# A change to a kernel

A Trainium2 kernel in raw Bass. Each change is traced through the code before it is run; then its result is given, and at the end why.

## The inputs

From the reference program:

~~~python
kernel_name = 'mk_seq_postln_d1_jaxref_r4_e3fa3f'
~~~

The reference program's inputs, by name, type and shape:

~~~text
L0_attn_x: float32 [4, 1024, 256]
L0_attn_w_wave: float32 [256, 24]
L0_attn_b_wave: float32 [24]
L0_attn_w_query: float32 [256, 128]
L0_attn_b_query: float32 [128]
L0_attn_key_weight: float32 [16]
L0_attn_w_se1: float32 [256, 64]
L0_attn_b_se1: float32 [64]
L0_attn_w_se2: float32 [64, 256]
L0_attn_b_se2: float32 [256]
L0_attn_w_out: float32 [256, 256]
L0_ffn_ln1_w: float32 [256]
L0_ffn_ln1_b: float32 [256]
L0_ffn_w_qkv: float32 [256, 768]
L0_ffn_w_proj: float32 [256, 256]
L0_ffn_ln2_w: float32 [256]
L0_ffn_ln2_b: float32 [256]
L0_ffn_gate_w: float32 [256, 8]
L0_ffn_gate_b: float32 [8]
L0_ffn_w1: float32 [8, 256, 1024]
L0_ffn_w2: float32 [8, 1024, 256]
~~~

## The kernel

This version passes the check below. Parts that the changes do not touch are left out, as marked.

~~~python
import concourse.bass as bass
from concourse import mybir
from contextlib import ExitStack
F32 = mybir.dt.float32
F32R = mybir.dt.float32r
BF16 = mybir.dt.bfloat16
I32 = mybir.dt.int32
U16 = mybir.dt.uint16
ALU = mybir.AluOpType
ACT = mybir.ActivationFunctionType
AX = mybir.AxisListType
P = 128
B, L, C = 4, 1024, 256
TOKENS = B * L
TILES = TOKENS // P
BT = L // P
KC = C // P
WH, POS, REACH = 8, 16, 16
WINDOWS = 17 * P + 4 * 2 * 16
# ... lines 20 to 22 left out
SE = C // 4
H, DK = 16, 16
E, HID = 8, 1024
MT = TILES + E - 1
# ... lines 27 to 30 left out
    def __init__(self, eng, sem, base=0):
        self.eng, self.sem, self.base, self.n = eng, sem, base, 0
# ... lines 33 to 36 left out
    def wait(self, n=None):
# ... lines 38 to 41 left out
def build(nc, io, dr):
    with ExitStack() as top:
        sems = {}
        def sem(name):
            assert name not in sems
            sems[name] = top.enter_context(nc.semaphore(name))
            return sems[name]
        def sb(ctx, name, shape, dt=F32):
            return ctx.enter_context(nc.sbuf_tensor(name, shape, dt))
# ... lines 51 to 56 left out
        opening = Opening(sem, lambda *a: sb(top, *a))
        with ExitStack() as wave:
# ... lines 59 to 62 left out
            weights = sb(wave, "ws_A", [P, WH // 2, WINDOWS])
# ... lines 64 to 71 left out
        w_in = sem("experts_in")
# ... lines 73 to 84 left out
        expert, at = sb(top, "expert", [MT, 1], I32), sb(top, "tile_row", [MT, 1], I32)
# ... lines 86 to 92 left out
class Grid:
    NK = REACH + 1
    FAR = 100
    EDGE = 16
# ... lines 97 to 189 left out
def project_waves(nc, sem, sb, ps, io, ident, identb, grid):
# ... lines 191 to 201 left out
    w_in, rows_in, x_in = sem("wave_w_in"), sem("wave_rows_in"), [sem(f"wave_x_in{i}") for i in range(2)]
# ... lines 203 to 214 left out
    with nc.Block() as block:
# ... lines 216 to 257 left out
        def _(a):
# ... lines 259 to 263 left out
            def evacuate(b):
# ... lines 265 to 268 left out
                nc.scalar.copy(xT[b % 2][:, 1, :], pT[:, 1, :]).then_inc(evac, 1)
            def activate(b):
# ... lines 271 to 274 left out
                nc.scalar.activation(act[:], pre[:], ACT.Silu).then_inc(silued, 1)
            def squash(b):
                a.wait_ge(silued, b + 1)
                at = tanhs[:, b * BT:(b + 1) * BT, :, :]
                nc.scalar.activation(at[:, :, 0:3:2, :], act4[:, :, 0:3:2, :], ACT.Tanh, scale=0.5).then_inc(tanhed, 1)
                nc.scalar.activation(at[:, :, 1, :], act4[:, :, 1, :], ACT.Tanh).then_inc(tanhed, 1)
# ... lines 281 to 294 left out
        def _(pe):
# ... lines 296 to 322 left out
            pe.wait_ge(w_in, 2 * 16)
# ... lines 324 to 333 left out
        def _(dve):
            v = nc.vector
            def bias_add(b):
# ... lines 337 to 339 left out
                v.tensor_tensor(pre[:].rearrange("p (s t) n -> p s t n", t=2), pW3,
                                bias[:].unsqueeze(1).unsqueeze(1).to_broadcast([P, BT // 2, 2, NW]),
                                ALU.add).then_inc(biased, 1)
# ... lines 343 to 385 left out
def wave_sampling(nc, sem, sb, ps, io, dr, ident, identb, par, A, grid, gates, later, later_in, opening):
    MAGIC = 1.5 * 2.0 ** 23
    NEAR, EDGE = 2, Grid.EDGE
# ... lines 389 to 416 left out
    with ExitStack() as ctx:
# ... lines 418 to 465 left out
        with nc.Block() as block, nc.allow_non_contiguous_dma(reason="per-channel vectors"):
            @block.sync
            def _(sp):
# ... lines 469 to 480 left out
                def open_gate():
# ... lines 482 to 484 left out
                    for i in range(2):
                        sp.dma_start(opening.oT[:, i, :, :], dr["outT"].rearrange("(k p) n -> p k n", p=P)[:, :, i * (G * P):(i + 1) * (G * P)]).then_inc(opening.o_in[i], 16)
                    sp.wait_ge(ready, READY0 + (2 * B - 1) * (WH * G))
                    sp.dma_start(opening.xc, io["L0_attn_x"].rearrange("b l c -> (b l) c")[0:G * P, :].rearrange("(t p) c -> p t c", p=P)).then_inc(opening.x_in, 16)
# ... lines 489 to 506 left out
            def _(pool):
# ... lines 508 to 510 left out
                def unit(n, g):
                    pool.wait_ge(full, FULL0 + (n - 1) * UCH + NCH)
                    for r in range(G):
                        pool.wait_ge(kstep, KSTEP0 + (n * G + r + 1) * KSTEPS)
                        nc.gpsimd.tensor_tensor(HE[:, r, :, :, :], edges(HB[:], [0, QUAD], g, r), none, ALU.add).then_inc(hit_edge, 1)
                    for q in range(2):
                        pool.wait_ge(full, FULL0 + (n - 1) * UCH + NCH * (1 + QUAD * (q + 1)))
                        for r in range(G):
                            pool.wait_ge(ready, READY0 + (n * WH + QUAD * q + QUAD - 1) * G + r + 1)
                            nc.gpsimd.tensor_tensor(AE[q][:, r, :, :, :], edges(A[:], [WTOT, QUAD], g, r), none, ALU.add).then_inc(edge, 1)
# ... lines 521 to 526 left out
            def _(a):
                a.sem_inc(ready, READY0)
                a.sem_inc(acc_out, OUT0)
                def locate(n, g, r):
                    t = slice(n * G + r, n * G + r + 1)
                    a.wait_ge(rounded, n * G + r + 1)
                    nc.scalar.activation(raw[r % 2][:, 0:width[g][r]], mrows(g, r), ACT.Identity,
                                         bias=par["mid"][:, t], scale=par["invf"][:, t]).then_inc(raw_ready, 1)
                def place(n, g, r):
                    w, t = width[g][r], slice(n * G + r, n * G + r + 1)
                    a.wait_ge(rounded, ROUNDED0 + n * G + r + 1)
                    nc.scalar.activation(pos[r % 2][:, 0:w], step[r % 2][:, 0:w], ACT.Identity,
                                         bias=par["lpos"][:, t], scale=par["freq"][:, t]).then_inc(placed, 1)
                def exps(n, g, h):
# ... lines 541 to 543 left out
                    for r in range(G):
# ... lines 545 to 547 left out
                        nc.scalar.activation(A[:, h % QUAD, cols(g, r)], KB[g][:, cols(g, r)], ACT.Exp,
                                             bias=par["beta"][:, t, h], scale=par["alpha"][:, t, h]).then_inc(ready, 1)
                def drain(n, hq):
                    a.wait_ge(mm, MM0 + n * 2 + hq + 1)
                    a.wait_ge(ot_out[hq], n * 16)
                    nc.scalar.copy(ot[hq][:], acc[hq][:]).then_inc(acc_out, 1)
# ... lines 554 to 566 left out
                def nearest(u):
                    t, b = grid.half(u), slice(u * B // 2, (u + 1) * B // 2)
                    a.wait_ge(sums, u * SUMS + TURNED)
                    nc.scalar.copy(amT[:, b.start * P:b.stop * P], acc[0][:, b.start * P:b.stop * P]).then_inc(powers, 1)
                    a.wait_ge(ranges, grid.event(u + 1, grid.SPACED))
                    nc.scalar.activation(P_[:, u, 0, :, :], am[:, b, 1, :], ACT.Exp, scale=-1.0).then_inc(powers, 1)
                    nc.scalar.activation(env[:, t, :], grid.reach[:, t, :], ACT.Exp, scale=-1.0).then_inc(powers, 1)
# ... lines 574 to 602 left out
                a.wait_ge(opening.se1, 1)
                nc.scalar.activation(opening.s1, squeezed, ACT.Silu, bias=gates[4][:, 0:1]).then_inc(opening.silu1, 1)
                a.wait_ge(opening.half, 1)
                a.wait_ge(opening.se2, opening.EXCITES)
                for k in range(KC):
                    nc.scalar.activation(opening.th[:, k, :].rearrange("p (h n) -> p h n", h=2), excited[:, :, k, :], ACT.Tanh,
                                         bias=opening.hb2[:, k:k + 1], scale=0.5).then_inc(opening.tanhed, 1)
                drain(2 * B - 1, 1)
            @block.vector
            def _(dve):
# ... lines 613 to 616 left out
                def steps(n, g, r, link):
                    w, k = width[g][r], n * G + r
                    t, u = slice(n * G + r, n * G + r + 1), r % 2
                    if link == 0:
                        dve.wait_ge(raw_ready, k + 1)
                        v.tensor_scalar(step[u][:, 0:w], raw[u][:, 0:w], MAGIC, MAGIC, ALU.add, ALU.subtract).then_inc(whole, 1)
# ... lines 623 to 629 left out
                    elif link == LATER:
                        dve.wait_ge(placed, k + 1)
                        v.scalar_tensor_tensor(out=pos[u][:, 0:w], in0=pos[u][:, 0:w], scalar=par["phase"][:, t],
                                               in1=mrows(g, r), op0=ALU.add, op1=ALU.subtract).then_inc(kstep, 1)
# ... lines 634 to 698 left out
                v.scalar_tensor_tensor(out=par["beta"][:].rearrange("p (b t) h -> p b (t h)", t=BT), in0=am[:, :, 1, :], scalar=-1.0, in1=lnD,
                                       op0=ALU.mult, op1=ALU.subtract).then_inc(ranges, 1)
# ... lines 701 to 706 left out
                v.tensor_scalar(opening.hb2[:], gates[5][:], 0.5, None, ALU.mult).then_inc(opening.half, 1)
                dve.wait_ge(opening.tanhed, KC)
                dve.wait_ge(opening.o_in[0], 16)
                v.scalar_tensor_tensor(out=opening.gated, in0=opening.th, scalar=1.0, in1=opening.oT[:, 0, :, :],
                                       op0=ALU.add, op1=ALU.mult).then_inc(opening.gate, 1)
            @block.tensor
            def _(pe):
                pe.sem_inc(full, FULL0)
                pe.sem_inc(mm, MM0)
                def turn(n, g, h, c):
# ... lines 717 to 728 left out
                    for s in m:
                        to = slice((s - m[0]) * P, (s - m[0] + 1) * P)
                        if s < NS:
                            j, r = slots[g][s]
                            at = off[g][r] + EDGE + (j - near(g, r)[0]) * P
# ... lines 734 to 742 left out
                def products(n, g, hq, i):
                    at = n // 2 % 2
                    order = [j for j in range(BT) if any(jj == j for jj, _ in slots[g])]
                    if i == 0:
                        pe.wait_ge(free, FREE0 + n * UCH + NCH * (1 + QUAD * (hq + 1)))
                        pe.wait_ge(acc_out, OUT0 + (n - 1) * 2 + hq + 1)
                        for r in range(G):
                            for h4 in range(QUAD):
                                nc.tensor.matmul(acc[hq][h4 * WD:(h4 + 1) * WD, r * P:(r + 1) * P],
                                                 xe[at][:, G * g + r, QUAD * hq + h4, :],
# ... lines 753 to 757 left out
                    for h4 in range(QUAD):
                        h = QUAD * hq + h4
                        last = nc.tensor.matmul(acc[hq][h4 * WD:(h4 + 1) * WD, rs[0] * P:(rs[-1] + 1) * P],
                                                xb[at][:, j, h * WD:(h + 1) * WD],
# ... lines 762 to 809 left out
                pe.wait_ge(opening.o_in[0], 16)
                pe.wait_ge(free, 2 * B * UCH + 1)
                for k in range(KC):
                    for h in range(2):
                        last = nc.tensor.matmul(squeezed[h * SE:(h + 1) * SE, :], gates[0][:, k, :],
                                                opening.oT[:, 0, k, h * opening.HALF:(h + 1) * opening.HALF], start=(k == 0), stop=(k == KC - 1))
                last.then_inc(opening.se1, 1)
                for i in range(2):
                    products(2 * B - 1, 1, 1, i)
                pe.wait_ge(opening.silu1, 1)
                pe.wait_ge(free, 2 * B * UCH + 2)
                for k in range(KC):
                    for h in range(2):
                        nc.tensor.matmul(excited[:, h, k, :], gates[1][h * SE:(h + 1) * SE, k, :], opening.s1[h * SE:(h + 1) * SE, :],
                                         start=True, stop=True).then_inc(opening.se2, 1)
                for i in range(2, NJ):
                    products(2 * B - 1, 1, 1, i)
class Opening:
    T = 4
    N = T * P
    HALF = N // 2
    EXCITES = 2 * KC
    def __init__(self, sem, sb):
        x, xe, steps, hits = sb("lent_x", [P, 2048]), sb("lent_xe", [P, 2048]), sb("lent_steps", [P, WINDOWS // 2]), sb("lent_hits", [P, 21 * P // 2])
        self.x, self.xe = x[:].rearrange("p (t c) -> p t c", t=BT), xe[:].rearrange("p (t h d) -> p t h d", t=BT, h=WH)
        self.steps, self.hits = steps[:].bitcast(BF16), hits[:].bitcast(BF16).rearrange("p (s l) -> p s l", l=P)
        self.oT = x[:].rearrange("p (o k n) -> p o k n", o=2, k=KC)
# ... lines 837 to 842 stand in the diff
        self.se1, self.silu1, self.se2, self.tanhed, self.gate = (sem("gp_" + n) for n in ("se1", "silu1", "se2", "tanh", "gated"))
        self.out_stored = [sem(f"ws_ot_out{i}") for i in range(2)]
class First:
    RING = 4
    def __init__(self, sem, first_in, first_loaded, weights, x2):
        (self.yT, self.y0), (self.first_in, self.y_in, self.y0_in) = first_in, first_loaded
        self.wp, self.x2 = weights[0], x2
        self.outed, self.added = (sem("pg_" + n) for n in ("projected", "added"))
        self.T = self.y0[0].shape[1]
# ... lines 852 to 855 left out
    def load_y0(self, eng, y0, i, first, tiles):
        eng.dma_start(self.y0[i % 2][:, 0:tiles, :], y0[first * P:(first + tiles) * P, :].rearrange("(t p) c -> p t c", p=P)).then_inc(self.y0_in[i % 2], 16)
# ... lines 858 to 862 left out
class Outputs:
    PARTS = 4
    QUARTER = L // 4
# ... lines 866 to 889 left out
    def store(self, sp, w):
        b, pair = w // (H // 2), w % (H // 2)
        sp.wait_ge(self.yd, w + 1)
        for h in range(2):
            rows = self.yT[(2 * pair + h) * DK:(2 * pair + h + 1) * DK, b * L:(b + 1) * L].rearrange("d (p c j) -> d p c j", p=2, c=2)
            for c in range(2):
                at = (2 * h + c) * 2 * DK
                sp.dma_start(rows[:, :, c, :], self.oe[w % 2][at:at + DK, :].rearrange("d (p j) -> d p j", p=2)).then_inc(self.y_out[w % 2], 16)
    def stored(self, eng, b):
        for sem in self.y_out:
            eng.wait_ge(sem, (b + 1) * (H // 4) * self.MOVES)
class Scores:
    STACK = [(0, 0), (0, 1), (1, 0)]
    BASE = 64
    ROWS = DK * len(STACK)
    FULL = ROWS + 2
    RING = 4
    PIECES = 2 * BT
    MAXIMA = 2 * PIECES
    TOPS = 3
    TURN = 8
    Q = 32
# ... lines 912 to 916 left out
    def load(self, eng, u, of_q, of_k):
        for h in range(2):
            for n, (pq, pk) in enumerate(self.STACK):
                at = slice(h * self.BASE + n * DK, h * self.BASE + (n + 1) * DK)
                eng.dma_start(self.qst[u][at, :].bitcast(F32), of_q(pq, h)).then_inc(self.ld[u], 16)
                eng.dma_start(self.kst[u][at, :].bitcast(F32), of_k(pk, h)).then_inc(self.ld[u], 16)
    def tops(self, dve, w):
        u = w % 2
        c = Chain(dve, self.split, w * self.TOPS)
        hi, lo = (self.top2[u][:, n * self.PIECES:(n + 1) * self.PIECES] for n in range(2))
        c.link(dve.tensor_tensor(self.top_[:], self.mx[u][:, :, 0], self.mx[u][:, :, 1], ALU.max))
        c.link(dve.tensor_scalar(hi, self.top_[:], -1.0, None, ALU.mult))
        c.link(dve.scalar_tensor_tensor(out=lo, in0=self.top_[:], scalar=-1.0, in1=hi.bitcast(F32), op0=ALU.mult, op1=ALU.subtract))
        dve.transpose(self.turned[u][:], self.top2[u][:].bitcast(F32)).then_inc(self.topT, 1)
    def store_top(self, eng, w):
# ... lines 932 to 934 left out
        for h in range(2):
            at = h * self.BASE + self.ROWS
            eng.dma_start(self.qst[w % self.RING][at:at + 2, :].bitcast(F32),
                          self.tops_d[w, :, :, :].rearrange("(n h t) i j -> h n (t i j)", n=2, h=2)[h]).then_inc(self.rows_in, 16)
def attention_buffers(sem, sb, tops_d):
# ... lines 940 to 943 left out
    a.mx, a.top_ = [sb(f"at_mx{i}", [P, a.PIECES, 2]) for i in range(2)], sb("at_top", [P, a.PIECES])
    a.top2, a.turned = [sb(f"at_top2{i}", [P, a.Q], F32R) for i in range(2)], [sb(f"at_topT{i}", [P, a.Q]) for i in range(2)]
    a.ld = [sem(f"at_load{i}") for i in range(a.RING)]
    a.y0_out, a.v_out, a.split_out = sem("gp_y_out"), sem("gp_v_out"), [sem(f"gp_split_out{i}") for i in range(4)]
    a.one_rows, a.red, a.mxmm, a.topT, a.split = (sem("at_" + n) for n in ("ones", "reduced", "maxima", "topT", "top_split"))
    a.top_out, a.rows_in = sem("at_top_out"), sem("at_top_rows")
    a.tops_d = tops_d
# ... lines 951 to 983 stand in the diff
    LATE = [pM[:], pO[:, 0:2, :].rearrange("p t c -> p (t c)"), pO[:, 2:4, :].rearrange("p t c -> p (t c)")]
    AHEAD = 2
    FIRST = CHUNKS - att.MAXIMA // 8
    pQ = [ps(f"gp_pQ{i}", [P, N]) for i in range(3)]
    o_in, x_in = opening.o_in, opening.x_in
    se1, silu1, se2, tanhed, gate = opening.se1, opening.silu1, opening.se2, opening.tanhed, opening.gate
# ... lines 990 to 1000 stand in the diff
        chunk(0, None, True)
        chunk(1, 0, True)
        for i in range(2, CHUNKS - 1):
            chunk(i, i - 1, True)
        chunk(CHUNKS - 1, CHUNKS - 2, False)
    with nc.Block() as block, nc.allow_non_contiguous_dma(reason="per-channel vectors"):
        @block.sync
        def _(sp):
            def load_sums(i):
                sp.wait_ge(se1, i)
                for stored in opening.out_stored:
                    sp.wait_ge(stored, 16 * (i + 1))
                sp.dma_start(oT[:, bass.ds(i % 2, 1), :, :].rearrange("p o k n -> p (o k) n"), oT_d[:, :, bass.ds(i * N, N)]).then_inc(o_in[i % 2], 16)
            def load_x(i):
                sp.wait_ge(added, i)
                sp.dma_start(xc, tokens(x_d, i)).then_inc(x_in, 16)
            def store_split(c, q):
                sp.wait_ge(lo, c * 4 + q + 1)
                dst = dr["qs"] if q < 2 else dr["ks"]
                sp.dma_start(dst.rearrange("s (k p) n -> k p s n", p=P)[q % 2, :, :, bass.ds(c * N, N)],
                             split[q][:].bitcast(F32)).then_inc(s_out[q], 16)
            def store_v(c):
                sp.wait_ge(vd, c * 2 + 2)
                sp.dma_start(tokens(dr["v"], c), vb[:].rearrange("p t h d -> p t (h d)")).then_inc(v_out, 16)
            def load_scores(u):
                done = L // N * 16
# ... lines 1027 to 1035 left out
            def chunk(i, prev):
                if i + 1 < CHUNKS:
                    load_x(i + 1)
                if i + 2 < CHUNKS:
                    load_sums(i + 2)
                if FIRST - 1 <= i < FIRST - 1 + AHEAD:
                    load_scores(i - (FIRST - 1))
                if prev is not None:
                    for q in range(3):
                        store_split(prev, q)
                sp.wait_ge(y0d, i * T + T)
                sp.dma_start(tokens(dr["y0"], i), y0[:]).then_inc(y_out, 16)
# ... lines 1048 to 1053 stand in the diff
                chunk(i, i - 1)
            att.store_top(sp, 0)
            for q in range(4):
                store_split(CHUNKS - 1, q)
            store_v(CHUNKS - 1)
        @block.scalar
        def _(a):
            def gate_in(i):
                a.wait_ge(se1, i + 1)
                if i:
                    a.wait_ge(se2, i * EXCITES)
                nc.scalar.activation(s1, p1, ACT.Silu, bias=bse1[:, 0:1]).then_inc(silu1, 1)
            def gate_out(i):
                if i:
                    a.wait_ge(gate, i)
                for k in range(KC):
                    a.wait_ge(se2, i * EXCITES + EXCITES)
# ... lines 1071 to 1083 stand in the diff
                a.activation(split[q][:, 0, :], pQ[q % 3][:], ACT.Copy, scale=DK ** -0.5 if q < 2 else 1.0).then_inc(hi, 1)
            def values(c, q):
                a.wait_ge(part, c * PARTS + q + 1)
                a.wait_ge(v_out, c * 16)
                if c == 0:
                    a.wait_ge(ones, 3)
                a.copy(vb[:, 2 * (q - 4):2 * (q - 4) + 2, :, 0:DK],
                       pQ[q % 3][:].rearrange("p (t h d) -> p t h d", t=2, h=H)).then_inc(vd, 1)
            def chunk(i, prev, more):
                output(i)
                if prev is not None:
# ... lines 1095 to 1100 stand in the diff
                if more:
                    gate_out(i + 1)
                if prev is not None:
                    top(prev, 3)
                    values(prev, 4)
                    values(prev, 5)
                z(i)
            ahead(a, chunk)
            for q in range(4):
                top(CHUNKS - 1, q)
            nc.scalar.activation(warm[:], hb2[:, 0:1], ACT.Exp)
            for q in range(4, 6):
                values(CHUNKS - 1, q)
        @block.vector
        def _(dve):
            v = nc.vector
            def low(c, q):
# ... lines 1118 to 1123 stand in the diff
                    dve.wait_ge(outed, i)
                v.scalar_tensor_tensor(out=gated, in0=th, scalar=1.0,
                                       in1=oT[:, bass.ds(i % 2, 1), :, :].rearrange("p o k n -> p (o k) n"), op0=ALU.add,
                                       op1=ALU.mult).then_inc(gate, 1)
            def peak(n):
                w, m = n // att.MAXIMA, n % att.MAXIMA
                nt, kh, h = m // 4, m // 2 % 2, m % 2
                dve.wait_ge(att.mxmm, n + 1)
                v.reduce_max(att.mx[w][:, h * BT + nt, kh:kh + 1], LATE[n % 3] if w else pM[:], AX.X).then_inc(att.red, 1)
            def peaks(i, first, last):
                if i >= FIRST:
# ... lines 1135 to 1144 stand in the diff
                dve.wait_ge(stats, i * T + T)
                v.tensor_copy(seen[:], st[:, T - 1, 0:1])
                for t in range(T):
                    v.bn_aggr(mv[:, t, :], st[:, t, :]).then_inc(aggred, 1)
                peaks(i, 2, 3)
                if prev is not None:
                    low(prev, 0)
                peaks(i, 3, 4)
                if prev is not None:
# ... lines 1154 to 1157 left out
                for t in range(T):
                    v.tensor_scalar(y0[:, t, :], res[:, t, :], mv[:, t, 0:1], rs[:, t:t + 1],
                                    ALU.subtract, ALU.mult).then_inc(y0d, 1)
                peaks(i, 4, 5)
                dve.wait_ge(inv, i * INV + INV)
                for t in range(T):
                    dve.wait_ge(y0d, i * T + t + 1)
                    v.tensor_scalar(n1[:, t, :], y0[:, t, :], rs2[:, t:t + 1], None, ALU.mult).then_inc(n1d, 1)
                peaks(i, 5, 6)
                if prev is not None:
                    low(prev, 2)
# ... lines 1169 to 1178 stand in the diff
            peak(att.MAXIMA + 1)
            n = att.MAXIMA + 2
            for q in range(PARTS):
                if q < 4:
                    low(CHUNKS - 1, q)
                for _ in range(LAST[q]):
                    peak(n)
                    n += 1
        @block.gpsimd
        def _(pool):
# ... lines 1189 to 1198 left out
            def chunk(i):
# ... lines 1200 to 1202 left out
                c.link(g.tensor_tensor(ve[:], mv[:, :, 1], eps[:], ALU.add))
                c.link(g.tensor_tensor(rs[:], ve[:], power[:], ALU.pow))
                c.link(g.tensor_tensor(vn[:], mv[:, :, 1], rs[:], ALU.mult))
                c.link(g.tensor_tensor(ve[:], vn[:], rs[:], ALU.mult))
                c.link(g.tensor_tensor(vn[:], ve[:], eps[:], ALU.add))
                c.link(g.tensor_tensor(rs2[:], vn[:], power[:], ALU.pow))
            one_rows(0)
# ... lines 1210 to 1216 stand in the diff
            for i in range(1, CHUNKS):
                chunk(i)
        @block.tensor
# ... lines 1220 to 1241 stand in the diff
                if i:
                    pe.wait_ge(silu1, i)
                if i >= 2:
                    pe.wait_ge(zd, (i - 1) * KC)
                for k in range(KC):
                    for h in range(2):
                        last = nc.tensor.matmul(pA[h * SE:(h + 1) * SE, 0, 0:HALF], wse1[:, k, :],
                                                oT[:, bass.ds(i % 2, 1), k, h * HALF:(h + 1) * HALF], start=(k == 0), stop=(k == KC - 1))
                last.then_inc(se1, 1)
            def excite(i):
                pe.wait_ge(silu1, i + 1)
                if i:
                    pe.wait_ge(silu3, i)
                for k in range(KC):
                    for h in range(2):
                        nc.tensor.matmul(pE[:, h, k, :], wse2[h * SE:(h + 1) * SE, k, :],
                                         s1[h * SE:(h + 1) * SE, :], start=True, stop=True).then_inc(se2, 1)
            def peak(n):
# ... lines 1260 to 1263 left out
                if w:
                    pe.wait_ge(silu3, CHUNKS)
# ... lines 1266 to 1269 left out
                nc.tensor.matmul(LATE[n % 3] if w else pM[:], att.rows(att.qst[w], h, att.ROWS)[:, nt * P:(nt + 1) * P],
                                 att.rows(att.kst[w], h, att.ROWS)[:, kh * N:(kh + 1) * N], start=True, stop=True).then_inc(att.mxmm, 1)
# ... lines 1272 to 1274 left out
            def chunk(i, prev, more):
                pe.wait_ge(gate, i + 1)
                if prev is not None:
                    pe.wait_ge(silu3, i)
                for t in range(T):
                    if t == T // 2:
                        peaks(i, 0)
                    for k in range(KC):
                        last = nc.tensor.matmul(pO[:, t, :], gated[:, k, t * P:(t + 1) * P], wout[:, k, :],
# ... lines 1284 to 1286 left out
                if prev is not None:
# ... lines 1288 to 1291 left out
                if prev is not None:
# ... lines 1293 to 1298 left out
                if prev is not None:
# ... lines 1300 to 1303 left out
                for t in range(T):
                    pe.wait_ge(n1d, i * T + t + 1)
                    for k in range(KC):
                        last = nc.tensor.transpose(pA[:, k, t * P:(t + 1) * P], n1[:, t, k * P:(k + 1) * P], ident[:])
# ... lines 1308 to 1313 left out
            for q in range(PARTS):
                parts(CHUNKS - 1, q)
# ... lines 1316 to 1318 left out
def attention(nc, sem, sb, ps, io, dr, ident, w2, w_in, later, later_in, first, outputs, att, pads_sent):
    UNITS = B * H // 2
    ROWS, FULL, RING, LOADS = att.ROWS, att.FULL, att.RING, att.LOADS
    HALF, QUARTER = L // 2, outputs.QUARTER
    CHUNKS = TOKENS // HALF
# ... lines 1324 to 1334 left out
    pt = sb("at_p", [P, BUFS, 2, HALF])
    pst = [ps(f"at_pst{i}", [P, HALF]) for i in range(BANKS)]
    pmx = [ps(f"at_pmx{i}", [P, 2, HALF]) for i in range(SLOTS)]
    padrow, padded = sb("at_padrow", [P, ROW]), sem("at_padded")
    pacc = ps("at_pacc", [P, HALF])
    scored, exped, pv = (sem("at_" + n) for n in ("scored", "exp", "pv"))
    paired, taken = sem("at_paired"), sem("at_slot_taken")
    pO = [pmx[n][:].rearrange("p x n -> p (x n)").rearrange("p (t c) -> p t c", c=C) for n in range(2)]
    with nc.Block() as block, nc.allow_non_contiguous_dma(reason="per-channel vectors"):
# ... lines 1344 to 1349 left out
        def _(sp):
            def load(w):
                b, pair, u = w // (H // 2), w % (H // 2), w % RING
                if pair in (0, 2):
                    for done in [att.v_out] + att.split_out:
                        sp.wait_ge(done, 16 * (L // HALF) * (b + 1))
# ... lines 1356 to 1360 left out
            def load_w2(w):
                i, q, hc = w // RING, w % RING // 2, HID // P // 2
                sp.dma_start(w2[:, q * hc:(q + 1) * hc, i:i + 1, :],
                             io["L0_ffn_w2"][i:i + 1, q * hc * P:(q + 1) * hc * P, :].rearrange("e (t p) n -> p t e n", p=P)).then_inc(w_in, 16)
# ... lines 1365 to 1391 left out
            sp.wait_ge(att.y0_out, 16 * CHUNKS)
            sp.wait_ge(w_in, 16 * 2 * E)
# ... lines 1394 to 1410 left out
        def _(a):
            def out(w, p):
# ... lines 1413 to 1415 left out
                at = p * QUARTER
                a.copy(oe[w % 2][:, at:at + QUARTER], pacc[:, at:at + QUARTER]).then_inc(oed, 1)
            a.wait_ge(att.y0_out, 16 * CHUNKS)
# ... lines 1419 to 1431 left out
        def _(dve):
# ... lines 1433 to 1451 left out
            ins.then_inc(first.added, 1)
        @block.tensor
        def _(pe):
# ... lines 1455 to 1464 left out
            def scores(n, h):
# ... lines 1466 to 1469 left out
                nc.tensor.matmul(pst[k % BANKS][:], att.rows(kst[u], h, FULL)[:, t * P:(t + 1) * P],
                                 att.rows(qst[u], h, FULL)[:, p * HALF:(p + 1) * HALF], start=True, stop=True).then_inc(scored, 1)
            def values(n):
# ... lines 1473 to 1477 left out
                for h in range(2):
                    for c in range(2):
                        at = (2 * h + c) * 2 * DK
# ... lines 1481 to 1510 left out
def projection_weights(sb, io):
    Q = 32
    wp, gw, gb = sb("pg_wproj", [P, KC, C]), sb("pg_gw", [P, KC, Q]), sb("pg_gb", [P, E])
    ln_w, ln_b = sb("pg_lnw", [P, KC]), sb("pg_lnb", [P, KC])
    loads = [(wp[:], io["L0_ffn_w_proj"].rearrange("(k p) n -> p k n", p=P)),
# ... lines 1516 to 1520 left out
def project_and_route(nc, sem, sb, ps, io, dr, ident, weights, w_in, expert, at, first, outputs, first_rows, rows_in, w1, w1_in, x2, pads_sent):
    SIZES = [4] * (TILES // 4 - 1) + [2, 2]
    FIRST = [sum(SIZES[:i]) for i in range(len(SIZES) + 1)]
    CHUNKS = len(SIZES)
    UNITS = B * H // 2
    T = max(SIZES)
    N = T * P
    INV = 2
    wp, gw, gb, ln_w, ln_b = weights
    yT = first.yT
    y0 = first.y0
    zT = sb("pg_zT", [P, KC, N])
    RING = 4
    rows = [sb(f"pg_rows{i}", [P, T, ROW]) for i in range(RING)]
    Q = 32
# ... lines 1536 to 1541 left out
    tiles, start, hop, ends = (sb("pg_" + n, [MT, E]) for n in ("tiles", "start", "hop", "ends"))
# ... lines 1543 to 1545 left out
    st, mv, seen = sb("pg_st", [P, T, 6]), sb("pg_mv", [P, T, 2]), sb("pg_seen", [P, 1])
    eps, root, rs, shift = sb("pg_eps", [P, 1]), *(sb("pg_" + n, [P, T]) for n in ("root", "rs", "shift"))
    pO, pN, pG = [ps(f"pg_pO{i}", [P, T, C]) for i in range(2)], ps("pg_pN", [P, KC, N]), ps("pg_pG", [P, T * Q])
# ... lines 1549 to 1555 left out
    outed, added = first.outed, first.added
    stats, aggred, rooted, inv, n2d, nT, zd, gated = (sem("pg_" + n) for n in (
# ... lines 1558 to 1560 left out
    WAITS = 16 * (len(weights) + Q // E - 1)
# ... lines 1562 to 1568 left out
    with nc.Block() as block, nc.allow_non_contiguous_dma(reason="per-channel vectors"):
# ... lines 1570 to 1636 left out
        def _(a):
            a.wait_ge(w_in, WAITS)
            def scale(i):
# ... lines 1640 to 1642 left out
                for k in range(KC):
                    a.activation(zT[:, k, 0:SIZES[i] * P], pN[:, k, 0:SIZES[i] * P], ACT.Identity, bias=ln_b[:, k:k + 1],
                                 scale=ln_w[:, k:k + 1]).then_inc(zd, 1)
            def deviation(i):
# ... lines 1647 to 1650 left out
                a.activation(root[:, 0:SIZES[i]], mv[:, 0:SIZES[i], 1], ACT.Sqrt, bias=eps[:, 0:1]).then_inc(rooted, 1)
            def normalise(i):
# ... lines 1653 to 1656 left out
                for t in range(SIZES[i]):
                    a.activation(rows[i % RING][:, t, 0:C], x2[i % 2][:, t, :], ACT.Identity, bias=shift[:, t:t + 1],
                                 scale=rs[:, t:t + 1]).then_inc(n2d, 1)
# ... lines 1660 to 1667 left out
        def _(dve):
            v = nc.vector
            dve.wait_ge(w_in, WAITS)
# ... lines 1671 to 1697 left out
            def add(i):
# ... lines 1699 to 1704 left out
                v.tensor_tensor(x2[i % 2][:, 0:n, :], pO[i % 2][:, 0:n, :], y0[i % 2][:, 0:n, :], ALU.add).then_inc(added, 1)
            def spread(i):
                n = SIZES[i]
                dve.wait_ge(added, i + 1)
                for t in range(n):
                    v.bn_stats(st[:, t, :], x2[i % 2][:, t, :]).then_inc(stats, 1)
# ... lines 1711 to 1714 left out
                for t in range(n):
                    v.bn_aggr(mv[:, t, :], st[:, t, :]).then_inc(aggred, 1)
            def invert(i):
# ... lines 1718 to 1723 left out
                v.scalar_tensor_tensor(out=shift[:, 0:n], in0=mv[:, 0:n, 0], scalar=-1.0, in1=rs[:, 0:n], op0=ALU.mult, op1=ALU.mult).then_inc(inv, 1)
            def keep(i):
# ... lines 1726 to 1728 left out
                v.tensor_tensor(rows[i % RING][:, 0:n, C:2 * C], x2[i % 2][:, 0:n, :], y0[i % 2][:, 0:n, :], ALU.add).then_inc(summed, 1)
# ... lines 1730 to 1744 left out
            dve.wait_ge(placed, CHUNKS)
# ... lines 1746 to 1763 left out
            v.tensor_scalar(expert[:], exf[:], 1.0, None, ALU.subtract).then_inc(table, 1)
            v.scalar_tensor_tensor(out=at[:], in0=atf[:], scalar=js128[:], in1=lastf[:], op0=ALU.add, op1=ALU.min).then_inc(table, 1)
            assert c.n + 2 == TABLE
        @block.tensor
        def _(pe):
            pe.wait_ge(w_in, WAITS)
            def project(i):
                first.loaded(pe, i)
                if i >= 2:
                    pe.wait_ge(added, i - 1)
# ... lines 1774 to 1778 left out
            def turn_n(i):
                if i:
                    pe.wait_ge(zd, i * KC)
# ... lines 1782 to 1799 left out
            def gate(i):
                pe.wait_ge(zd, i * KC + KC)
# ... lines 1802 to 1822 left out
def experts(nc, sem, sb, ps, io, dr, ident, w2, weights, expert, at, row, row_in, w1, w1_in):
    HC = HID // P
    ln_w, ln_b = weights[3:5]
    ROWS, WBUFS, OUTS = len(row), len(w1), 4
    xo = [sb(f"ex_out{i}", [P, C]) for i in range(OUTS)]
    x, st, mv, seen = sb("ex_x", [P, C]), sb("ex_st", [P, 6]), sb("ex_mv", [P, 2]), sb("ex_seen", [P, 1])
    eps, power, ve, rs = (sb("ex_" + n, [P, 1]) for n in ("eps", "power", "ve", "rs"))
    zr, zT = ([sb(f"ex_{n}{i}", [P, KC, P]) for i in range(2)] for n in ("zr", "zT"))
    Q = 32
# ... lines 1832 to 1834 left out
    turned, zd, up, gelu, down, added = (sem("ex_" + n) for n in ("turned", "zT", "up", "gelu", "down", "added"))
# ... lines 1836 to 1979 left out
def kernel(**inputs):
# ... lines 1981 to 1984 left out
    arrays, io = {}, {}
    for name in _INS:
        a = _np.ascontiguousarray(inputs[name])
        arrays[f"in_{name}"] = a
        io[name] = nc.dram_tensor(f"in_{name}", list(a.shape), mybir.dt.from_np(a.dtype), kind="ExternalInput").ap()
    io["out"] = nc.dram_tensor("out_0", [B, L, C], F32, kind="ExternalOutput").ap()
# ... lines 1991 to 1994 left out
~~~

## The check

Each version is built for the chip and then run in the instruction-level simulator with its race detector on. The run must end, and the outputs must be finite and agree with the reference within bounds. A version can fail by a data race, a semaphore race, a deadlock, NaN or inf, wrong values, a read of memory that it has not written, or a refusal by the build. The simulator fills memory that was never written with NaN and refuses most reads of bytes that still belong to an earlier tile. The race detector takes semaphore waits and drains, with what follows from them, as order. Queue order serves between TensorE's matmuls and transposes, except in the row-tile case below; on another engine it does not order a compute instruction's write after an earlier compute instruction's read, whatever the distance. It also counts as data races, when nothing orders them, two engines on one PSUM bank and 32-partition quadrant, reads included; two matmuls from different row tiles of one tiling mode into one bank and quadrant; and two Pool instructions in which different Q7 cores both read or both write the same 16 partitions, the cores being counted from each operand's start partition. A wait on an engine's compute instruction covers its earlier compute instructions. Most reads of SBUF or PSUM bytes last written under another tensor's name are refused, padding included.

## Change 1, to the kernel above

~~~diff
--- before.py
+++ after.py
@@ -837,6 +837,9 @@
         self.th, self.gated = (xe[:, i * KC * self.N:(i + 1) * KC * self.N].rearrange("p (k n) -> p k n", k=KC) for i in range(2))
         self.xc, self.s1 = steps[:, 0:self.T * C].rearrange("p (t c) -> p t c", c=C), hits[:, 0:self.HALF]
         self.yT = [a[:, at:at + KC * self.N].rearrange("p (k n) -> p k n", k=KC) for a, at in ((xe, 0), (xe, KC * self.N), (steps, 0), (hits, 0))]
+        self.zT = hits[:, self.HALF:self.HALF + KC * self.N].rearrange("p (k n) -> p k n", k=KC)
+        at = self.HALF + KC * self.N
+        self.st, self.mv = (hits[:, at + a * self.T:at + b * self.T].rearrange("p (t n) -> p t n", t=self.T) for a, b in ((0, 6), (6, 8)))
         self.residuals = [x[:, i * self.T * C:(i + 1) * self.T * C].rearrange("p (t c) -> p t c", c=C) for i in range(2)]
         self.hb2 = sb("gp_hb2", [P, KC])
         self.o_in, self.x_in, self.half = [sem(f"gp_o_in{i}") for i in range(2)], sem("gp_x_in"), sem("gp_half_bias")
@@ -951,33 +954,35 @@
     return a
 def gate_weights(sb, io):
     wse1, wse2, wout = sb("gp_wse1", [P, KC, SE]), sb("gp_wse2", [2 * SE, KC, P]), sb("gp_wout", [P, KC, C])
-    wqkv, bse1, bse2 = sb("gp_wqkv", [P, KC, 3 * C]), sb("gp_bse1", [2 * SE, 1]), sb("gp_bse2", [P, KC])
+    wlo, bse1, bse2 = sb("gp_wlo", [P, KC, 3 * C], F32R), sb("gp_bse1", [2 * SE, 1]), sb("gp_bse2", [P, KC])
     ln_w, ln_b = sb("gp_lnw", [P, KC]), sb("gp_lnb", [P, KC])
     loads = [(wse1[:], io["L0_attn_w_se1"].rearrange("(k p) n -> p k n", p=P)),
              (wse2[0:SE], io["L0_attn_w_se2"].rearrange("s (k p) -> s k p", p=P)),
              (wse2[SE:], io["L0_attn_w_se2"].rearrange("s (k p) -> s k p", p=P)),
              (wout[:], io["L0_attn_w_out"].rearrange("(k p) n -> p k n", p=P)),
-             (wqkv[:], io["L0_ffn_w_qkv"].rearrange("(k p) n -> p k n", p=P)),
              (bse1[0:SE], io["L0_attn_b_se1"].rearrange("(s o) -> s o", o=1)),
              (bse1[SE:], io["L0_attn_b_se1"].rearrange("(s o) -> s o", o=1)),
              (bse2[:], io["L0_attn_b_se2"].rearrange("(k p) -> p k", p=P)),
              (ln_w[:], io["L0_ffn_ln1_w"].rearrange("(k p) -> p k", p=P)),
              (ln_b[:], io["L0_ffn_ln1_b"].rearrange("(k p) -> p k", p=P))]
-    return (wse1, wse2, wout, wqkv, bse1, bse2, ln_w, ln_b), loads
+    return (wse1, wse2, wout, wlo, bse1, bse2, ln_w, ln_b), loads
 def gate_and_project(nc, sem, sb, ps, io, dr, ident, weights, w_in, opening, att):
     T, N, HALF, EXCITES = opening.T, opening.N, opening.HALF, opening.EXCITES
     CHUNKS = TOKENS // N
     PARTS = 6
-    wse1, wse2, wout, wqkv, bse1, bse2, ln_w, ln_b = weights
+    wse1, wse2, wout, wlo, bse1, bse2, ln_w, ln_b = weights
     hb2, oT, xc, s1, th, gated = opening.hb2, opening.oT, opening.xc, opening.s1, opening.th, opening.gated
-    so, res, y0, n1 = sb("gp_so", [P, T, C]), sb("gp_res", [P, T, C]), sb("gp_y0", [P, T, C]), sb("gp_n1", [P, T, C])
-    st, mv = sb("gp_st", [P, T, 6]), sb("gp_mv", [P, T, 2])
+    res, y0, n1 = sb("gp_res", [P, T, C]), sb("gp_y0", [P, T, C]), sb("gp_n1", [P, T, C])
+    st, mv = opening.st, opening.mv
     eps, power = sb("gp_eps", [P, T]), sb("gp_power", [P, T])
     seen, warm = sb("gp_seen", [P, 1]), sb("gp_warm", [P, 1])
     ve, rs, vn, rs2 = (sb("gp_" + n, [P, T]) for n in ("ve", "rs", "vn", "rs2"))
-    zT = sb("gp_zT", [P, KC, N])
+    zT, whi = opening.zT, sb("gp_whi", [P, KC, 3 * C], F32R)
+    zhi, zlo = (sb("gp_" + n, [P, KC, N], F32R) for n in ("zhi", "zlo"))
+    PIECES = [(whi, zhi), (wlo, zhi), (whi, zlo)]
     split = [sb(f"gp_split{i}", [P, 2, N], F32R) for i in range(4)]
     vb = sb("gp_v", [P, T, H, 2 * DK])
+    wqkv = vb[:].rearrange("p t h d -> p (t h d)")[:, 0:KC * 3 * C].rearrange("p (k n) -> p k n", k=KC)
     pA, pO, pM = ps("gp_pA", [P, KC, N]), ps("gp_pO", [P, T, C]), ps("gp_pM", [P, N])
     p1, pE = pA[:, 0, 0:HALF], pO[:].rearrange("p (h k) c -> p h k c", k=KC)
     LAST = 3, 3, 3, 2, 2, 1
@@ -990,11 +995,13 @@
     ones, outed, silu3 = (sem("gp_" + n) for n in ("consts", "wout", "silu3"))
     added, stats, aggred, inv, y0d, n1d, turned, zd = (sem("gp_" + n) for n in ("added", "stats", "aggr", "rstd", "y0", "n1", "turned", "z"))
     part, hi, lo, vd = (sem("gp_" + n) for n in ("part", "hi", "lo", "v"))
+    pieces_hi, pieces_lo = sem("gp_pieces_hi"), sem("gp_pieces_lo")
     y_out, v_out, s_out = att.y0_out, att.v_out, att.split_out
     INV = 6
     oT_d = dr["outT"].rearrange("(k p) n -> p k n", p=P)
     x_d = io["L0_attn_x"].rearrange("b l c -> (b l) c")
-    WAITS = 16 * (len(weights) + 2)
+    WAITS = 16 * (len(weights) + 1)
+    PROJECTION = WAITS + 16
     def tokens(d, i):
         return d[bass.ds(i * N, N), :].rearrange("(t p) c -> p t c", p=P)
     def ahead(eng, chunk):
@@ -1048,6 +1055,8 @@
                 if prev is not None:
                     store_split(prev, 3)
                     store_v(prev)
+            sp.wait_ge(w_in, WAITS)
+            sp.dma_start(wqkv, io["L0_ffn_w_qkv"].rearrange("(k p) n -> p k n", p=P)).then_inc(w_in, 16)
             chunk(0, None)
             chunk(1, 0)
             for i in range(2, CHUNKS):
@@ -1071,13 +1080,15 @@
                     nc.scalar.activation(th[:, k, :].rearrange("p (h n) -> p h n", h=2), pE[:, :, k, :], ACT.Tanh, bias=hb2[:, k:k + 1], scale=0.5).then_inc(tanhed, 1)
             def output(i):
                 a.wait_ge(outed, i + 1)
-                a.wait_ge(added, i)
-                nc.scalar.activation(so[:], pO[:], ACT.Silu, scale=0.5).then_inc(silu3, 1)
+                a.wait_ge(y0d, i * T)
+                nc.scalar.activation(res[:], pO[:], ACT.Silu, scale=0.5).then_inc(silu3, 1)
             def z(i):
                 a.wait_ge(turned, i + 1)
                 for k in range(KC):
                     nc.scalar.activation(zT[:, k, :], pA[:, k, :], ACT.Identity, bias=ln_b[:, k:k + 1],
                                          scale=ln_w[:, k:k + 1]).then_inc(zd, 1)
+                    a.wait_ge(zd, i * KC + k + 1)
+                    a.copy(zhi[:, k, :], zT[:, k, :]).then_inc(pieces_hi, 1)
             def top(c, q):
                 a.wait_ge(part, c * PARTS + q + 1)
                 a.wait_ge(s_out[q], c * 16)
@@ -1095,6 +1106,9 @@
                     top(prev, 0)
                 if more:
                     gate_in(i + 1)
+                if i == 0:
+                    a.wait_ge(w_in, PROJECTION)
+                    a.copy(whi[:], wqkv).then_inc(pieces_hi, 1)
                 if prev is not None:
                     top(prev, 1)
                     top(prev, 2)
@@ -1118,6 +1132,10 @@
                 dve.wait_ge(hi, c * 4 + q + 1)
                 v.scalar_tensor_tensor(out=split[q][:, 1, :], in0=pQ[q % 3][:], scalar=DK ** -0.5 if q < 2 else 1.0,
                                        in1=split[q][:, 0, :].bitcast(F32), op0=ALU.mult, op1=ALU.subtract).then_inc(lo, 1)
+            def low_z(i):
+                for k in range(KC):
+                    dve.wait_ge(pieces_hi, 1 + i * KC + k + 1)
+                    v.tensor_tensor(zlo[:, k, :], zT[:, k, :], zhi[:, k, :].bitcast(F32), ALU.subtract).then_inc(pieces_lo, 1)
             def gate_sums(i):
                 dve.wait_ge(tanhed, i * KC + KC)
                 if i:
@@ -1135,10 +1153,12 @@
                     for n in range(first, last):
                         peak((i - FIRST) * 8 + n)
             def chunk(i, prev, more):
+                if prev is not None:
+                    low_z(prev)
                 peaks(i, 0, 2)
                 dve.wait_ge(silu3, i + 1)
                 dve.wait_ge(x_in, i * 16 + 16)
-                v.tensor_tensor(res[:], so[:], xc, ALU.add).then_inc(added, 1)
+                v.tensor_tensor(res[:], res[:], xc, ALU.add).then_inc(added, 1)
                 dve.wait_ge(added, i + 1)
                 for t in range(T):
                     v.bn_stats(st[:, t, :], res[:, t, :]).then_inc(stats, 1)
@@ -1169,10 +1189,14 @@
                 peaks(i, 6, 7)
                 if more:
                     gate_sums(i + 1)
+                if i == 0:
+                    dve.wait_ge(pieces_hi, 1)
+                    v.tensor_tensor(wlo[:], wqkv, whi[:].bitcast(F32), ALU.subtract).then_inc(pieces_lo, 1)
                 if prev is not None:
                     low(prev, 3)
                 peaks(i, 7, 8)
             ahead(dve, chunk)
+            low_z(CHUNKS - 1)
             dve.wait_ge(att.red, att.MAXIMA)
             att.tops(v, 0)
             peak(att.MAXIMA)
@@ -1210,7 +1234,7 @@
             chunk(0)
             for stored in opening.out_stored:
                 pool.wait_ge(stored, 16 * CHUNKS)
-            pool.wait_ge(gate, 2)
+            pool.wait_ge(pieces_lo, 1)
             g.memset(vb[:, :, :, DK:2 * DK], 1.0).then_inc(ones, 1)
             pool.wait_ge(ones, 3)
             one_rows(att.RING // 2)
@@ -1220,22 +1244,25 @@
         def _(pe):
             pe.wait_ge(w_in, WAITS)
             def parts(c, q):
-                pe.wait_ge(zd, c * KC + KC)
+                pe.wait_ge(pieces_hi, 1 + c * KC + KC)
                 if q < 3:
                     pe.wait_ge(vd, c * 2)
                     pe.wait_ge(lo, c * 4)
                 else:
                     pe.wait_ge(lo, c * 4 + q - 2)
-                if q < 4:
-                    for k in range(KC):
-                        last = nc.tensor.matmul(pQ[q % 3][:], wqkv[:, k, q * P:(q + 1) * P], zT[:, k, :],
-                                                start=(k == 0), stop=(k == KC - 1))
-                else:
-                    for t in range(2):
+                pe.wait_ge(pieces_lo, 1 + c * KC)
+                for t in range(1 if q < 4 else 2):
+                    for n, (w, z) in enumerate(PIECES):
+                        if n == len(PIECES) - 1:
+                            pe.wait_ge(pieces_lo, 1 + c * KC + KC)
                         for k in range(KC):
-                            tile = 2 * (q - 4) + t
-                            last = nc.tensor.matmul(pQ[q % 3][:, t * C:(t + 1) * C], zT[:, k, tile * P:(tile + 1) * P],
-                                                    wqkv[:, k, 2 * C:3 * C], start=(k == 0), stop=(k == KC - 1))
+                            ends = dict(start=(n == 0 and k == 0), stop=(n == len(PIECES) - 1 and k == KC - 1))
+                            if q < 4:
+                                last = nc.tensor.matmul(pQ[q % 3][:], w[:, k, q * P:(q + 1) * P], z[:, k, :], **ends)
+                            else:
+                                tile = 2 * (q - 4) + t
+                                last = nc.tensor.matmul(pQ[q % 3][:, t * C:(t + 1) * C], z[:, k, tile * P:(tile + 1) * P],
+                                                        w[:, k, 2 * C:3 * C], **ends)
                 last.then_inc(part, 1)
             def squeeze(i):
                 pe.wait_ge(o_in[i % 2], i // 2 * 16 + 16)
~~~

### Trace

1. Hunks in order.
 - `Opening`: `zT`, `st`, `mv` become views of `lent_hits`.
 - `gate_weights`: `gp_wqkv` goes and F32R `gp_wlo` takes its place; one DMA leaves `loads`.
 - `gate_and_project`: `gp_so`, `gp_zT`, `gp_st`, `gp_mv` go; `whi`, `zhi`, `zlo` come; `wqkv` is a view of `vb`.
 - Two new semaphores, `pieces_hi` and `pieces_lo`; `WAITS` shrinks; `PROJECTION` is new.
 - SP: a DMA into `wqkv`.
 - ACT: Silu into `res`, a `zhi` copy, a `whi` copy.
 - DVE: `low_z`, an in-place add, `wlo`.
 - Pool: `gate` 2 is replaced by `pieces_lo` 1.
 - PE: three products per projection part.

2. Do the lent views fit? `lent_hits` holds 21*128/2 = 1344 floats. `s1` takes 0:256 and `zT` takes 256:1280. `st` starts at 256+1024 = 1280 and takes 4*6 floats, to 1304. `mv` takes 1304:1312. All are in bounds and disjoint. `yT[3]` is `hits[:, 0:1024]` and overlaps `zT`, but the printed loads through `First` belong to the attention phase, a later block. The name remains `lent_hits`, and each view is written before it is read: `st` by `bn_stats`, `mv` by `bn_aggr`, `zT` by the activation.

3. Do the load counts match? The loads are wse1, wse2 twice, wout, bse1 twice, bse2, ln_w, ln_b: nine. `WAITS` is 16*(8+1) = 144, which is nine. The tuple keeps eight members, so `gates[4]` and `gates[5]` still mean bse1 and bse2. The tenth DMA is issued behind `sp.wait_ge(w_in, WAITS)`, so its increments cannot fill the 144 early. `PROJECTION` = 160 needs all of its 16. No ambiguous wait arises.

4. Does `wqkv` survive in `vb` until it is used? `vb` has 4*16*32 = 2048 floats and the view takes 1536. ACT reads it for `whi` after 160. DVE reads it and `whi` after `pieces_hi` 1 and posts `pieces_lo` 1. Pool then waits `pieces_lo` 1, memsets the upper halves and posts the third `ones`. ACT's first `values` waits `ones` 3. Both overwrites follow both reads.

5. The DMA itself raises another question. Pool waits for all `opening.out_stored` before touching `vb`, while the new SP DMA waits only `w_in`. If `gp_v`, or a new tensor such as `whi` or `zhi`, lay over a wave output buffer `ot` still being stored, no wait on that store would stand before the write. The allocations of `ot` and of the buffers between are among the left-out lines, so overlap is not shown. The same Pool wait also precedes `one_rows(att.RING // 2)`, which could be what it guards. This stays an open risk.

6. `pieces_hi` by hand. In chunk 0, ACT posts `whi` as 1, and `z(0)` posts 2 and 3. `low_z(0)` waits 1+0+k+1 = 2, then 3. For i = 4 the waits are 10 and 11; for i = 7 they are 16 and 17, the total being 1+8*2 = 17. Each `zhi` copy waits `zd` at i*2+k+1, its own engine's preceding activation, so the ACT read after write has a semaphore.

7. `pieces_lo` by hand. `wlo` posts 1 at the end of DVE chunk 0. `low_z(0)`, in chunk 1, posts 2 and 3; `low_z(7)` comes after `ahead` and posts 16 and 17. `parts(0, q)` waits `pieces_hi` 3 and `pieces_lo` 1, then 3 before the third piece. `parts(7, q)` waits 17, 15, then 17. `wlo` is ready for piece two and `zlo` for piece three.

8. Are `zT`, `zhi` and `zlo` overwritten too soon? ACT runs `values(prev, 5)` before `z(i)`, and that waits `part` at prev*6+6. The last part waits for both `zlo` pieces, which follow DVE's reads of `zT` and `zhi`. So `z(i)` writes after PE and DVE have finished. `low_z(i)` waits on `z(i)`'s copies and inherits that order for `zlo`. The three are single-buffered but closed.

9. Can the added waits form a cycle? In chunk 0 ACT does output, `gate_in(1)`, `whi`, `gate_out(1)`, `z(0)`. DVE posts `n1d`, does `gate_sums(1)` on ACT's tanh, then `wlo`, which needs `whi`, already earlier on ACT. In chunk 1 DVE starts with `low_z(0)`, needing `z(0)`, which needs PE's transposes of chunk 0, which need `n1d` of chunk 0. PE's output product of chunk 1 needs `gate` 2, posted in DVE chunk 0. Pool does `chunk(0)` before its new wait, so DVE chunk 0 gets `inv`; then `pieces_lo` 1 frees it for chunk 1. At i = 7 nothing changes, and afterwards `low_z(7)` precedes tops and late peaks and depends only on `z(7)`. No cycle in the printed lines.

10. `res` in place of `so`: ACT waits `y0d` i*4 before Silu. At i = 0 this is 0; at i = 1 it is 4, after DVE's last read of `res` through `v.tensor_scalar(y0...)`, with the earlier `bn_stats` covered. The in-place add waits `silu3`, and the statistics wait `added`. Input and output coincide exactly in a two-source op, with no shifted overlap.

11. Operands: `zhi`, `zlo`, `whi`, `wlo` are F32R on both matmul sides. Parts 0 to 3 write N = 512, one bank. Parts 4 and 5 write two 256-column groups, one finished before the next starts. The Trainium skill says a start clears only bits over the bank, so the finished group keeps its data. The start flag is set only at n = 0, k = 0, once per group. DVE subtracts into F32R and reads the hi part bitcast to F32, as `low` already does. Matching shapes are [P,2,768] and [P,512].

12. Values: hi*hi + lo*hi + hi*lo drops only lo*lo, a tiny term. `PIECES` pairs (whi, zhi), (wlo, zhi), (whi, zlo) correctly, and the V columns 2C:3C are kept.

13. Space: added 6144+4096+4096 = 14336 bytes; removed 4096+4096+96+32 = 8320; net 6016 per partition. The total cannot be formed from printed lines. Moving even 128 bytes into lent memory suggests a tight fit, which leaves some build risk.

14. Weighing: the counts, lifetimes and wait graph close. The riskiest new access is the SP DMA into `vb`. Against its readers it is closed by `a.wait_ge(w_in, PROJECTION)` and `dve.wait_ge(pieces_hi, 1)`. Against unfinished stores of the wave phase no printed wait closes it, so a race there would be the first failure, with lack of space the next alternative. The expectation is a pass.

Verdict before the run: it passes the check (chance of passing: 63 in 100).

### Result

The version passed the check. It also gave the right result on a Trainium2 chip.

## Why change 1 passed

A near version failed with a data race:

~~~text
RaceCondition: Single-core race (core 0)
READ(gp_wlo) without proper synchronization with prior op WRITE(gp_wlo) which is DVE instruction #535, but this READ is only synchronized with DVE instructions through #534.
Prior Instruction I-5267 : DVE TensorTensor wait:S[gp_pieces_hi]>=1 out=[dt.float32r@gp_wlo_set:[[1536, 128], [1, 1536]]] in=[dt.float32@gp_v_set:[[2048, 128], [1, 1536]], dt.float32@gp_whi_set:[[1536, 128], [1, 1536]]] op=AluOpType.subtract  update:S[gp_pieces_lo]++1
[cut]
~~~

From that version to this one:

~~~diff
--- before.py
+++ after.py
@@ -1251,13 +1251,14 @@
                 else:
                     pe.wait_ge(lo, c * 4 + q - 2)
-                for n, (w, z) in enumerate(PIECES):
-                    if n == len(PIECES) - 1:
-                        pe.wait_ge(pieces_lo, 1 + c * KC + KC)
-                    for k in range(KC):
-                        ends = dict(start=(n == 0 and k == 0), stop=(n == len(PIECES) - 1 and k == KC - 1))
-                        if q < 4:
-                            last = nc.tensor.matmul(pQ[q % 3][:], w[:, k, q * P:(q + 1) * P], z[:, k, :], **ends)
-                        else:
-                            for t in range(2):
+                pe.wait_ge(pieces_lo, 1 + c * KC)
+                for t in range(1 if q < 4 else 2):
+                    for n, (w, z) in enumerate(PIECES):
+                        if n == len(PIECES) - 1:
+                            pe.wait_ge(pieces_lo, 1 + c * KC + KC)
+                        for k in range(KC):
+                            ends = dict(start=(n == 0 and k == 0), stop=(n == len(PIECES) - 1 and k == KC - 1))
+                            if q < 4:
+                                last = nc.tensor.matmul(pQ[q % 3][:], w[:, k, q * P:(q + 1) * P], z[:, k, :], **ends)
+                            else:
                                 tile = 2 * (q - 4) + t
                                 last = nc.tensor.matmul(pQ[q % 3][:, t * C:(t + 1) * C], z[:, k, tile * P:(tile + 1) * P],
~~~

The easiest break is PE's first read of `wlo`. DVE writes it late in chunk 0 and posts `pieces_lo` 1. The second entry of `PIECES` reads it from `parts(0, 0)` on. `pe.wait_ge(pieces_lo, 1 + c * KC)` stands before the products and demands 1 at c = 0. The wait on `pieces_hi` 3 covers `whi` and `zhi` only.

The near version waited on `pieces_lo` only before the last piece, for 3 at c = 0, after the `wlo` products. Its message names READ(gp_wlo) against the DVE subtract I-5267, which carries `gp_pieces_lo` ++1; that is the missing wait. The rule comes from the message and the check: a cross-engine read needs a wait that covers the write.

The same edit moved `t` outside the pieces. With `t` inside `k`, the start of the second 256-column half would clear the written bits of the first half's open group in that bank. The next product there would then overwrite its first one. That rule is the PSUM page's; the near run stopped at the race, so its values were not run. Here each half finishes before the next starts.

The trace in hindsight. The forecast was right. Step 7 decided it: `pieces_lo` 1 before the second piece, 3 before the third at c = 0, and 15 then 17 at c = 7. Step 11 closed the two groups in one bank. Recomputed counts agree: 144 and 160 on `w_in`, 17 on both piece semaphores, 1312 of 1344 floats lent, 6016 bytes net growth. Steps 5 and 13 left doubts resting on left-out allocations. The pass settles both for this build: no race from the `wqkv` load was reported and the space sufficed. The lines that would show why remain unprinted.

To carry over. When a matmul is split into hi and lo products, check that each operand piece has a wait before its first product, not only before the last, and that two column groups in one PSUM bank and quadrant are not open together when each begins with a start.
